# A change to a kernel

A Trainium2 kernel in raw Bass. Each change is traced through the code before it is run; then its result is given, and at the end why.

## The inputs

The reference program's inputs, by name, type and shape:

~~~text
x: float32 [4, 1024, 512]
cond_1024: float32 [4, 512]
mask_BxS_bf1: bool [4, 1024]
L0_cond_torus_dist: float32 [1, 1024, 1024]
L0_cond_ln1_g: float32 [512]
L0_cond_ln1_b: float32 [512]
L0_cond_Wqkv: float32 [512, 1536]
L0_cond_Wout: float32 [512, 512]
L0_cond_torus_scale: float32 [16]
L0_cond_ln2_g: float32 [512]
L0_cond_ln2_b: float32 [512]
L0_cond_W1: float32 [512, 2048]
L0_cond_b1: float32 [2048]
L0_cond_W2: float32 [2048, 512]
L0_cond_b2: float32 [512]
L0_cond_Wt: float32 [512, 1024]
L0_cond_bt: float32 [1024]
L1_cond_g1: float32 [512]
L1_cond_w_ada1: float32 [1024, 512]
L1_cond_b_ada1: float32 [1024]
L1_cond_w_qkv: float32 [1536, 512]
L1_cond_b_qkv: float32 [1536]
L1_cond_w_proj: float32 [512, 512]
L1_cond_b_proj: float32 [512]
L1_cond_g2: float32 [512]
L1_cond_w_ada2: float32 [1024, 512]
L1_cond_b_ada2: float32 [1024]
L1_cond_w_fc1: float32 [2048, 512]
L1_cond_b_fc1: float32 [2048]
L1_cond_w_fc2: float32 [512, 2048]
L1_cond_b_fc2: float32 [512]
~~~

## The kernel

This version passes the check below. Parts that the changes do not touch are left out, as marked.

~~~python
# ... lines 1 to 7 stand in the diff
HD = D // H
T = B * L
DC, FC, LT = D // P, F // P, L // P
BLK = 512
NBLK, TPB = T // BLK, BLK // P
NT = T // P
# ... lines 14 to 19 stand in the diff
        self.h, self.n, self.base = handle, 0, 0
    def up(self, by=1):
        self.n += by
        return self.h, by
class Engine:
    def __init__(self, e, own):
        self.e, self.own, self.seen = e, own, {}
    def wait_ge(self, sem, value):
        value += sem.base
        if value > self.seen.get(sem, 0):
            self.e.wait_ge(sem.h, value)
            self.seen[sem] = value
    def settle(self):
        self.wait_ge(self.own, self.own.n - self.own.base)
class Ring:
    def __init__(self, bufs):
        self.bufs, self.n, self.freed, self.at = bufs, 0, [()] * len(bufs), {}
    def take(self, eng, key, *freed):
        k = self.n % len(self.bufs)
        self.n += 1
        for sem, value in self.freed[k]:
            eng.wait_ge(sem, value)
        self.freed[k] = freed
        self.at[key] = self.bufs[k]
        return self.bufs[k]
class Loads:
    def __init__(self, bufs, sems):
        self.bufs, self.sems, self.n, self.freed, self.at = bufs, sems, 0, [()] * len(bufs), {}
    def take(self, eng, key, n_dma, *freed):
        k = self.n % len(self.bufs)
        self.n += 1
        for sem, value in self.freed[k]:
            eng.wait_ge(sem, value)
        self.freed[k] = freed
        self.at[key] = self.bufs[k], self.sems[k], self.sems[k].n - self.sems[k].base + 16 * n_dma
        return self.bufs[k], self.sems[k]
    def ready(self, eng, key):
        buf, sem, value = self.at[key]
        eng.wait_ge(sem, value)
        return buf
# ... lines 60 to 63 left out
        k, before = i % len(self.bufs), i // len(self.bufs)
# ... lines 65 to 70 left out
        for sem in self.sems:
# ... lines 72 to 77 left out
        self.sp = Engine(nc.sync, self.new_sem())
# ... lines 79 to 81 left out
class Stage:
    def __init__(self, K, name):
        self.K, self.nc, self.name, self.sems, self.n = K, K.nc, name, [], 0
# ... lines 85 to 92 left out
    def sem(self):
        s = self.K.spare.pop(0) if self.K.spare else self.K.new_sem()
        s.base = s.n
        self.sems.append(s)
        return s
    def sb(self, name, shape, dt=F32):
        return self.ctx.enter_context(self.nc.sbuf_tensor(f"{name}", shape, dt))
    def ps(self, name, shape, dt=F32):
        return self.ctx.enter_context(self.nc.psum_tensor(f"{name}", shape, dt))
# ... lines 102 to 105 left out
    def loads(self, name, n, shape, dt=F32):
        return Loads([self.sb(f"{name}{i}", shape, dt) for i in range(n)], [self.sem() for _ in range(n)])
    def stores(self, name, n, shape, dt=F32, n_dma=1):
        return Stores([self.sb(f"{name}{i}", shape, dt) for i in range(n)], [self.sem() for _ in range(n)], n_dma)
# ... lines 110 to 112 left out
def stage_qkv0(K):
    nc, a, pe, dve, act, pool, sp = K.nc, K.a, K.pe, K.dve, K.act, K.pool, K.sp
    with Stage(K, "A") as S:
        w_hi, w_lo = S.sb("wqkv_hi", [P, DC, 3 * D], F32R), S.sb("wqkv_lo", [P, DC, 3 * D], F32R)
        wtmp = S.loads("wtmpA", 2, [P, DC, D])
        xs = S.loads("xA", 3, [P, TPB, D])
        hT = S.sb("hT", [P, DC, BLK])
# ... lines 120 to 130 left out
        tp, mkr8 = S.sb("tp", [P, 2 * DC, B]), S.sb("mkr8", [B, L], U8)
        s_const, s_gelu, s_cond, s_ident, s_mod = S.sem(), S.sem(), S.sem(), S.sem(), S.sem()
        s_whi, s_wlo = S.sem(), S.sem()
        s_var, s_pow, s_x, s_turned, s_hT, s_hi, s_lo = (S.sem() for _ in range(7))
        s_mm, s_qhi, s_qlo, s_v = (S.sem() for _ in range(4))
        x_rows = a["x"].rearrange("b l d -> (b l) d")
        N_CONST = 7
        def load_x(i):
            x, s = xs.take(sp, i, 1, (s_turned, DC * (i + 1)))
            nc.sync.dma_start(x[:], x_rows[i * BLK:(i + 1) * BLK, :].rearrange("(t p) d -> p t d", p=P)).then_inc(*s.up(16))
        def load_w(j):
            t, s = wtmp.take(sp, j, 1, (s_wlo, j + 1))
            nc.sync.dma_start(t[:], a["L0_cond_Wqkv"][:, j * D:(j + 1) * D].rearrange("(c p) n -> p c n", p=P)).then_inc(*s.up(16))
        def sync_program():
            load_x(0)
            for dst, src in ((cT, a["condT"].rearrange("(c p) b -> p c b", p=P)), (wt, a["L0_cond_Wt"].rearrange("(c p) n -> p c n", p=P)),
                             (btT, a["L0_cond_bt_cols"]), (l1g, a["L0_cond_ln1_g_cols"]), (l1b, a["L0_cond_ln1_b_cols"]),
                             (K.ascale, a["L0_cond_torus_scale"].partition_broadcast(P)), (mkr8, a["mask"])):
                nc.sync.dma_start(dst[:], src).then_inc(*s_const.up(16))
# ... lines 150 to 169 left out
        def turn(i):
            x = xs.at[i][0]
            pe.wait_ge(s_x, i + 1)
            for c in range(DC):
                ps = ps_r.take(pe, ("turned", i, c), (s_hT, DC * i + c + 1))
                for t in range(TPB):
                    op = nc.tensor.transpose(ps[:, t * P:(t + 1) * P], x[:, t, c * P:(c + 1) * P], K.ident[:])
                op.then_inc(*s_turned.up())
        def tensor_program():
# ... lines 179 to 185 left out
            for i in range(NBLK):
                h, l = hi[i % 2], lo[i % 2]
                pe.wait_ge(s_lo, i + 1)
                for j in range(2 * DC + TPB):
                    if j == 6 and i + 1 < NBLK:
                        turn(i + 1)
                    if j < 2 * DC:
                        pe.wait_ge(s_wlo, j // DC + 1)
                        ps = ps_r.take(pe, ("mm", i, j), (s_qlo, 2 * DC * i + j + 1))
# ... lines 195 to 198 left out
                    else:
                        t = j - 2 * DC
                        pe.wait_ge(s_wlo, 3)
                        ps = ps_r.take(pe, ("mm", i, j), (s_v, TPB * i + t + 1))
# ... lines 203 to 207 left out
        def w_split_hi(j):
            t = wtmp.ready(act, j)
            nc.scalar.activation(w_hi[:, :, j * D:(j + 1) * D], t[:], ACT.Copy).then_inc(*s_whi.up())
# ... lines 211 to 214 left out
        def modulate(i):
# ... lines 216 to 218 left out
            for c in range(DC):
                act.wait_ge(s_turned, DC * i + c + 1)
                nc.scalar.activation(hT[:, c, :], ps_r.at["turned", i, c][:], ACT.Identity, bias=K.B0[:, c, b:b + 1],
                                     scale=K.G0[:, c, b:b + 1]).then_inc(*s_hT.up())
        def scalar_program():
            act.wait_ge(s_const, 16 * N_CONST)
# ... lines 225 to 229 left out
            for i in range(NBLK):
                for j in range(2 * DC):
# ... lines 232 to 235 left out
                    nc.scalar.activation(sg[:, 0, :], ps_r.at["mm", i, j][:], ACT.Copy,
                                         scale=-INV_SQRT_HD if j < DC else 1.0).then_inc(*s_qhi.up())
                for t in range(TPB):
                    vg = vst.room(act, TPB * i + t)
                    act.wait_ge(s_mm, (2 * DC + TPB) * i + 2 * DC + t + 1)
                    nc.scalar.activation(vg[:], ps_r.at["mm", i, 2 * DC + t][:], ACT.Copy).then_inc(*s_v.up())
        def stats(i):
            x = xs.ready(dve, i)
# ... lines 244 to 266 left out
        def low_half(i):
# ... lines 268 to 270 left out
            nc.vector.tensor_tensor(lo[i % 2][:], hT[:], hi[i % 2][:], ALU.subtract).then_inc(*s_lo.up())
        def vector_program():
            dve.wait_ge(s_ident, 1)
            nc.vector.tensor_copy(K.identb[:], K.ident[:]).then_inc(*dve.own.up())
# ... lines 275 to 277 left out
            dve.wait_ge(s_const, 16 * N_CONST)
# ... lines 279 to 303 left out
        def gpsimd_program():
            nc.gpsimd.memset(K.ident[:], 0.0).then_inc(*pool.own.up())
            nc.gpsimd.memset(K.ones[:], 1.0)
            nc.gpsimd.memset(K.mhalf[:], -0.5)
            nc.gpsimd.memset(K.round[:], ROUND).then_inc(*pool.own.up())
# ... lines 309 to 311 left out
            for i in range(NBLK):
                pool.wait_ge(s_var, i + 1)
                nc.gpsimd.tensor_tensor(wk[i % 2][:, 1, :], wk[i % 2][:, 0, :], K.mhalf[:], ALU.pow).then_inc(*s_pow.up())
                pool.wait_ge(s_hT, DC * (i + 1))
                if i >= 2:
                    pool.wait_ge(s_mm, (2 * DC + TPB) * (i - 1))
                nc.gpsimd.tensor_scalar(hi[i % 2][:], hT[:], 1.0, 1.0, ALU.mult, ALU.mult).then_inc(*s_hi.up())
# ... lines 319 to 324 left out
QW = L // 4
# ... lines 326 to 328 left out
N_TILES = N_HEADS * LT
def stage_attention(K, lay):
    nc, a, pe, dve, act, pool, sp = K.nc, K.a, K.pe, K.dve, K.act, K.pool, K.sp
    bias = lay == 0
# ... lines 333 to 335 left out
    with Stage(K, f"T{lay}") as S:
# ... lines 337 to 348 left out
        po = S.ps(f"po{n_}", [P, QW])
        s_score, s_min, s_exp, s_turn, s_pv, s_ov, s_ovT, s_rec, s_out = (S.sem() for _ in range(9))
        s_cp_act, s_cp_dve = S.sem(), S.sem()
        if bias:
            dist = S.sb("dist", [P, LT, L])
            s_dist = [S.sem() for _ in range(LT)]
# ... lines 355 to 453 left out
        def copy_turned(s, g, engine):
# ... lines 455 to 461 left out
            if engine is act:
                nc.scalar.activation(dst, src, ACT.Copy).then_inc(*s_cp_act.up())
# ... lines 464 to 473 left out
        def scalar_program():
            for s in range(0, N_TILES + V_LAG + 4, 2):
                n, t = divmod(s - V_LAG - LT, LT)
                for i in range(2):
                    if 0 <= s - 2 < N_TILES:
                        exponential(s - 2 + i)
                    if n >= 0 and t == 0 and i == 0:
# ... lines 481 to 483 left out
                        nc.scalar.activation(ov[n % 2][:], po[:], ACT.Copy).then_inc(*s_ov.up())
# ... lines 485 to 547 left out
def stage_attention1(K):
    nc, a, pe, dve, act, pool, sp = K.nc, K.a, K.pe, K.dve, K.act, K.pool, K.sp
    ROWS = 3 * HD
    NW, TAIL = N_TILES // 4, 7
    with Stage(K, "T1") as S:
# ... lines 553 to 564 left out
        po = S.ps("po1", [P, 2 * QW])
        s_neg, s_score, s_min, s_mm, s_mt, s_mr, s_st, s_exp, s_two, s_pv, s_sum = (S.sem() for _ in range(11))
        s_row = [S.sem() for _ in range(2)]
        s_ov, s_turn, s_rec, s_out = (S.sem() for _ in range(4))
# ... lines 569 to 642 left out
        def turn_minima(n):
            ps = pst_r.take(pe, ("min", n), (s_mr, n + 1))
            pe.wait_ge(s_mm, n + 1)
            nc.tensor.transpose(ps[0:2 * LT, 0:P], mm[n % 2][:].bitcast(F32).rearrange("p a t -> p (a t)"), K.ident[:]).then_inc(*s_mt.up())
# ... lines 647 to 781 left out
    nc, a, pe, dve, act, pool, sp = K.nc, K.a, K.pe, K.dve, K.act, K.pool, K.sp
    outer = ExitStack()
    with outer:
        sb = lambda name, shape, dt=F32: outer.enter_context(nc.sbuf_tensor(name, shape, dt))
# ... lines 786 to 790 left out
def stage_outproj(K, w1h, w1l, w2h, w2l, raw_b):
    nc, a, pe, dve, act, pool, sp = K.nc, K.a, K.pe, K.dve, K.act, K.pool, K.sp
    with Stage(K, "C") as S:
# ... lines 794 to 796 left out
        o_l, x_l = S.loads("oC", 3, [P, D]), S.loads("xC", 5, [P, D])
# ... lines 798 to 802 left out
        hT = [S.sb(f"hTC{i}", [P, DC, P]) for i in range(2)]
# ... lines 804 to 807 left out
        s_To, s_oh, s_ol, s_mm, s_x, s_bn, s_ag, s_rs, s_xh, s_Tx, s_hT, s_hi, s_lo, s_xb = (S.sem() for _ in range(14))
        TAIL = 9
# ... lines 810 to 814 left out
        def load_w(j):
            src, _, _, kc, n = pieces_w[j]
            buf, s = raw.take(sp, j, 1, (s_wlo, j + 1))
            nc.sync.dma_start(buf[:].rearrange("p (c n) -> p c n", n=n), src.rearrange("(c p) n -> p c n", p=P)).then_inc(*s.up(16))
        def split_hi(j):
            _, hi_w, _, _, n = pieces_w[j]
            buf = raw.ready(act, j)
            nc.scalar.activation(hi_w, buf[:].rearrange("p (c n) -> p c n", n=n), ACT.Copy).then_inc(*s_whi.up())
        def split_lo(j):
            _, hi_w, lo_w, _, n = pieces_w[j]
# ... lines 825 to 877 left out
        def turn_h(i):
            ps = px_r.take(pe, i, (s_hT, i + 1))
            pe.wait_ge(s_xh, i + 1)
            for c in range(DC):
                op = nc.tensor.transpose(ps[:, c * P:(c + 1) * P], xh[i % 2][:, c * P:(c + 1) * P], K.ident[:])
            op.then_inc(*s_Tx.up())
# ... lines 884 to 891 left out
        def o_high(i):
            act.wait_ge(s_To, i + 1)
            if i >= 2:
                act.wait_ge(s_mm, i - 1)
            nc.scalar.activation(oh[i % 2][:], po_r.at[i][:].rearrange("p (c t) -> p c t", t=P), ACT.Copy).then_inc(*s_oh.up())
        def affine(i):
# ... lines 898 to 900 left out
            act.wait_ge(s_Tx, i + 1)
            for c in range(DC):
                op = nc.scalar.activation(hT[i % 2][:, c, :], px_r.at[i][:, c * P:(c + 1) * P], ACT.Identity,
                                          bias=b2[:, c:c + 1], scale=g2[:, c:c + 1])
            op.then_inc(*s_hT.up())
        def h_high(i):
            buf = hi.room(act, i)
            act.wait_ge(s_hT, i + 1)
            nc.scalar.activation(buf[:], hT[i % 2][:], ACT.Copy).then_inc(*s_hi.up())
# ... lines 910 to 927 left out
        def h_low(i):
            buf = lo.room(dve, i)
            dve.wait_ge(s_hi, i + 1)
            nc.vector.tensor_tensor(buf[:], hT[i % 2][:], hi.of(i)[0][:], ALU.subtract).then_inc(*s_lo.up())
# ... lines 932 to 935 left out
        def normalise(i):
            t = st[i % 8]
            dve.wait_ge(s_rs, i + 1)
            if i >= 2:
                dve.wait_ge(s_Tx, i - 1)
# ... lines 941 to 963 left out
        def inverse_root(i):
# ... lines 965 to 975 left out
            nc.gpsimd.tensor_tensor(r, r, w, ALU.mult).then_inc(*s_rs.up())
        def gpsimd_program():
            pool.wait_ge(s_vec, 48)
            for i in range(NT):
                inverse_root(i)
                buf = xb.room(pool, i)
                nc.gpsimd.tensor_tensor(buf[:], x_l.at[i][0][:], b2b[:], ALU.add).then_inc(*s_xb.up())
# ... lines 983 to 987 left out
def stage_fc0(K, w1h, w1l, w2h, w2l, raw_b):
    nc, a, pe, dve, act, pool, sp = K.nc, K.a, K.pe, K.dve, K.act, K.pool, K.sp
    LAG = 2
    with Stage(K, "M") as S:
        raw = Loads(raw_b, [S.sem() for _ in range(2)])
# ... lines 993 to 998 left out
        s_bpb, s_xb, s_xbst = S.sem(), S.sem(), S.sem()
# ... lines 1000 to 1010 left out
        s_f1, s_gf, s_gh, s_gl, s_f2, s_x2, s_xst = (S.sem() for _ in range(7))
        s_asum, s_tot, s_totr, s_tern, s_raw, s_cn, s_cT, s_cq, s_ada, s_emb, s_embr = (S.sem() for _ in range(11))
# ... lines 1013 to 1019 left out
        at = {}
# ... lines 1021 to 1103 left out
        def store_x2b(i, t):
            sp.wait_ge(s_xb, TPB * i + t + 1)
            nc.sync.dma_start(K.x2b_s[rows_of(i, t), :], xb2[:]).then_inc(*s_xbst.up(16))
        def fc1(u):
# ... lines 1108 to 1113 left out
            op.then_inc(*s_f1.up())
        def fc2(u):
            i, f = divmod(u, FC)
            h, l = gh[u % 3], gl[u % 3]
            pe.wait_ge(s_gl, u + 1)
            for t in range(TPB):
                if f == 0:
                    pe.wait_ge(s_x2, TPB * (i - 1) + t + 1 if i else 0)
                for n, (x, w) in enumerate(((h, w2h), (h, w2l), (l, w2h))):
                    op = nc.tensor.matmul(pacc[t][:], x[:, t * P:(t + 1) * P], w[:, f, :], start=f == 0 and n == 0, stop=f == FC - 1 and n == 2)
                op.then_inc(*s_f2.up())
        def tensor_work(kind, i, n, c, piece):
            if kind == "mean":
                q = [m for _, m in TERN_ORDER].index(n)
                pe.wait_ge(s_asum, sum(len(pieces(m)) for _, m in TERN_ORDER[:q + 1]))
# ... lines 1129 to 1156 left out
        def scalar_program():
            act.wait_ge(s_b1, 16)
            for u in range(N_STEP):
                f = u % FC
                act.wait_ge(s_f1, u + 1)
                if u >= 2:
                    act.wait_ge(s_gl, u - 1)
                nc.scalar.activation(gf[u % 2][:], pf_r.at[u][:], ACT.Gelu_apprx_tanh, bias=b1T[:, f:f + 1]).then_inc(*s_gf.up())
                if u >= 3:
                    act.wait_ge(s_f2, TPB * (u - 2))
                act.wait_ge(s_gf, u + 1)
                nc.scalar.activation(gh[u % 3][:], gf[u % 2][:], ACT.Copy).then_inc(*s_gh.up())
# ... lines 1169 to 1220 left out
        def with_bias(i, t):
# ... lines 1222 to 1226 left out
            nc.vector.tensor_tensor(xb2[:], x_l.at[i, t][0][:], bpb[:], ALU.add).then_inc(*s_xb.up())
        def vector_program():
# ... lines 1229 to 1244 left out
            for u in range(N_STEP + LAG):
                if u < N_STEP:
                    dve.wait_ge(s_gh, u + 1)
                    if u >= 3:
                        dve.wait_ge(s_f2, TPB * (u - 2))
                    nc.vector.tensor_tensor(gl[u % 3][:], gf[u % 2][:], gh[u % 3][:], ALU.subtract).then_inc(*s_gl.up())
                i, f = divmod(u - LAG, FC)
                if u >= LAG and f == FC - 1:
                    for t in range(TPB):
                        x = x_l.ready(dve, (i, t))
                        dve.wait_ge(s_f2, TPB * (u - LAG) + t + 1)
# ... lines 1256 to 1267 left out
def bias_rows(K, S, name, n, s_raw, s_split, s_row):
    nc, dve, sp = K.nc, K.dve, K.sp
# ... lines 1270 to 1284 left out
    def place():
        sp.wait_ge(s_split, 1)
        for row, (_, piece) in enumerate(PIECES):
# ... lines 1288 to 1290 left out
def inverse_pieces(K, rc, left, sc, winv, s_rc):
# ... lines 1292 to 1300 left out
    nc.gpsimd.tensor_tensor(rc[:, 5:6], left, rc[:, 3:4], ALU.subtract).then_inc(*s_rc.up())
def load_ada(K, S, i, s_g, s_b):
    nc, sp = K.nc, K.sp
# ... lines 1304 to 1308 left out
    def ready(b, s_G):
        K.pool.wait_ge(s_g, 16)
        K.pool.wait_ge(s_b[b], 32)
        nc.gpsimd.tensor_tensor(G[:, b, :], G[:, b, :], gg[:], ALU.mult).then_inc(*s_G.up())
    return G, Sh, load, ready
def stage_qkv1(K):
    nc, a, pe, dve, act, pool, sp = K.nc, K.a, K.pe, K.dve, K.act, K.pool, K.sp
    with Stage(K, "D") as S:
        wq, winv = S.sb("wtqkv", [P, DC, 3 * D], BF16), S.sb("winvD", [P, 1])
        x_l = S.loads("xD", 8, [P, D])
        xn, jx = [S.sb(f"xnD{i}", [P, D]) for i in range(4)], [S.sb(f"jxD{i}", [P, D]) for i in range(2)]
        junk = S.sb("sqD", [P, D])
        xq = [S.sb(f"xqD{i}", [P, D], BF16) for i in range(2)]
        xT = [S.sb(f"xTD{i}", [P, DC + 1, P], BF16) for i in range(2)]
# ... lines 1323 to 1327 left out
        px = S.ps("pxD", [P, 2 * D], BF16)
        pr, pT = {w: S.ps(f"p{w}D", [P, D]) for w in "qkv"}, {w: S.ps(f"pT{w}D", [P, DC, P]) for w in "qk"}
        s_w, s_g, s_braw, s_split, s_row, s_winv, s_G = (S.sem() for _ in range(7))
        s_ada = [S.sem() for _ in range(B)]
        s_sq, s_rs, s_xg, s_xn, s_sx, s_jx, s_dq, s_rc, s_xq, s_Tx, s_xT, s_v = (S.sem() for _ in range(12))
        s_m, s_e, s_T, s_hi, s_lo = ({w: S.sem() for w in "qkv"} for _ in range(5))
        TAIL = 8
        factor = {"q": -INV_SQRT_HD, "k": 1.0}
        brow, load_bias, split_bias, place_bias = bias_rows(K, S, "D", 3 * D, s_braw, s_split, s_row)
        def col(i, c):
            return sm[i % 16][:, c:c + 1]
        def load_x(i):
            x, s = x_l.take(sp, i, 1, (s_xg, i + 1), (s_sq, i + 1))
# ... lines 1341 to 1343 left out
        def sync_program():
# ... lines 1345 to 1352 left out
            for s in range(NT + TAIL):
# ... lines 1354 to 1370 left out
        def turn_x(i):
            pe.wait_ge(s_xq, i + 1)
            pe.wait_ge(s_rc, i + 1)
            if i >= 1:
                pe.wait_ge(s_xT, i)
            for c in range(DC):
                nc.tensor.transpose(px[:, c * P:(c + 1) * P], xq[i % 2][:, c * P:(c + 1) * P], K.identb[:])
            nc.tensor.transpose(px[:, D:D + P], rc[i % 2][:], K.identb[:]).then_inc(*s_Tx.up())
        def project(i, w):
            pe.wait_ge(s_xT, i + 1)
# ... lines 1381 to 1383 left out
            for d in range(DC):
                nc.tensor.matmul(pr[w][:], xT[i % 2][:, d, :], wq[:, d, cols], start=d == 0, stop=False)
            nc.tensor.matmul(pr[w][:], xT[i % 2][:, DC, :], brow[:, cols], start=False, stop=True).then_inc(*s_m[w].up())
        def turn_row(i, w):
# ... lines 1388 to 1390 left out
            for c in range(DC):
                op = nc.tensor.transpose(pT[w][:, c, :], row[w][i % 2][:, c * P:(c + 1) * P], K.ident[:])
            op.then_inc(*s_T[w].up())
        def tensor_program():
            pe.wait_ge(s_w, 16)
            pe.wait_ge(s_row, 48)
            for s in range(NT + TAIL):
# ... lines 1398 to 1407 left out
        def square(i):
            x = x_l.ready(act, i)
            if i >= 16:
                act.wait_ge(s_v, i - 15)
            act.wait_ge(s_sq, i)
            nc.scalar.activation(junk[:], x[:], ACT.Square, accum_out=col(i, 3)).then_inc(*s_sq.up())
        def round_x(i):
            act.wait_ge(s_sx, i + 1)
            if i >= 2:
                act.wait_ge(s_xq, i - 1)
            nc.scalar.activation(jx[i % 2][:], xn[i % 4][:], ACT.Identity, scale=col(i, 8), bias=K.round[:]).then_inc(*s_jx.up())
        def copy_xT(i):
            act.wait_ge(s_Tx, i + 1)
            if i >= 2:
                act.wait_ge(s_m["v"], i - 1)
            nc.scalar.activation(xT[i % 2][:], px[:, 0:D + P].rearrange("p (c q) -> p c q", q=P), ACT.Copy).then_inc(*s_xT.up())
        def scale_row(i, w):
# ... lines 1425 to 1428 left out
            nc.scalar.activation(row[w][i % 2][:], pr[w][:], ACT.Copy, scale=col(i, 9)).then_inc(*s_e[w].up())
        def high_half(i, w):
            buf, t = st[w].room(act, i // TPB), i % TPB
            act.wait_ge(s_T[w], i + 1)
            nc.scalar.activation(buf[:, 0, :, t * P:(t + 1) * P], pT[w][:], ACT.Copy, scale=factor[w]).then_inc(*s_hi[w].up())
        def scalar_program():
            for s in range(NT + TAIL):
# ... lines 1436 to 1448 left out
        def times_g(i):
            b = i * P // L
            x = x_l.ready(dve, i)
            dve.wait_ge(s_G, b + 1)
            if i >= 4:
                dve.wait_ge(s_jx, i - 3)
            nc.vector.tensor_tensor(xn[i % 4][:], x[:], G[:, b, :], ALU.mult).then_inc(*s_xg.up())
        def normalise(i):
            dve.wait_ge(s_rs, i + 1)
            dve.wait_ge(s_xg, i + 1)
            nc.vector.scalar_tensor_tensor(xn[i % 4][:], xn[i % 4][:], col(i, 5), Sh[:, i * P // L, :], ALU.mult, ALU.add).then_inc(*s_xn.up())
        def quantise(i):
            dve.wait_ge(s_jx, i + 1)
            if i >= 2:
                dve.wait_ge(s_Tx, i - 1)
            nc.vector.tensor_scalar(xq[i % 2][:], jx[i % 2][:], ROUND, 127.0, ALU.subtract, ALU.min).then_inc(*s_xq.up())
# ... lines 1465 to 1469 left out
        def largest(i):
            dve.wait_ge(s_xn, i + 1)
            nc.vector.tensor_reduce(col(i, 7), xn[i % 4][:], AX.X, ALU.max, apply_absolute_value=True).then_inc(*dve.own.up())
        def scale_v(i):
# ... lines 1474 to 1476 left out
            nc.vector.tensor_scalar(buf[:], pr["v"][:], col(i, 9), 1.0, ALU.mult, ALU.mult).then_inc(*s_v.up())
        def step(i):
            dve.settle()
            nc.vector.tensor_scalar(col(i, 7), col(i, 7), Q_EPS, 1.0 / 127.0, ALU.max, ALU.mult).then_inc(*dve.own.up())
            dve.settle()
            nc.vector.reciprocal(col(i, 8), col(i, 7)).then_inc(*s_sx.up())
        def vector_program():
            nc.vector.reciprocal(winv[:], K.wmean[:, 0:1]).then_inc(*s_winv.up())
            for s in range(NT + TAIL):
# ... lines 1486 to 1489 left out
                if 0 <= s - 2 < NT:
                    quantise(s - 2)
# ... lines 1492 to 1502 left out
        def inverse_root(i):
            v, r, t = col(i, 4), col(i, 5), col(i, 6)
            pool.wait_ge(s_sq, i + 1)
            nc.gpsimd.tensor_scalar(v, col(i, 3), 1.0 / D, RMS_EPS, ALU.mult, ALU.add).then_inc(*pool.own.up())
# ... lines 1507 to 1513 left out
            nc.gpsimd.tensor_tensor(r, r, t, ALU.mult).then_inc(*s_rs.up())
        def gpsimd_program():
# ... lines 1516 to 1519 left out
            for s in range(NT + TAIL):
                if 0 <= s - 2 < NT:
                    i = s - 2
                    pool.wait_ge(s_sx, i + 1)
                    nc.gpsimd.tensor_scalar(col(i, 9), col(i, 7), K.wmean[:, 0:1], 1.0, ALU.mult, ALU.mult).then_inc(*s_dq.up())
                    if i >= 2:
                        pool.wait_ge(s_Tx, i - 1)
                    inverse_pieces(K, rc[i % 2], col(i, 10), col(i, 8), winv[:], s_rc)
                if s < NT:
                    if s % LT == 0:
                        ready_b(s // LT, s_G)
                    inverse_root(s)
        sync_program()
        tensor_program()
        vector_program()
        scalar_program()
        gpsimd_program()
def stage_mlp1(K):
    nc, a, pe, dve, act, pool, sp = K.nc, K.a, K.pe, K.dve, K.act, K.pool, K.sp
    with Stage(K, "F") as S:
        wp, w1, w2 = S.sb("wtproj", [P, DC, D], BF16), S.sb("wtfc1", [P, DC, F], BF16), S.sb("wtfc2", [P, FC, D], BF16)
        bf2, winv = S.sb("bf2", [P, D]), S.sb("winv", [P, 1])
# ... lines 1542 to 1572 stand in the diff
        brow, load_bias, split_bias, place_bias = bias_rows(K, S, "F", F, s_b1, s_split, s_row)
        load_tile(0)
        nc.sync.dma_start(wp[:], K.tern_s["proj"].rearrange("(c p) n -> p c n", p=P)).then_inc(*s_wp.up(16))
        G, Sh, load_b, ready_b = load_ada(K, S, 2, s_g, s_ada)
        def sync_program():
            load_b(0)
            load_tile(1)
            load_bias(a["L1_cond_b_fc1"])
            nc.sync.dma_start(w1[:], K.tern_s["fc1"].rearrange("(c p) n -> p c n", p=P)).then_inc(*s_w1.up(16))
            load_tile(2)
            nc.sync.dma_start(bf2[:], a["L1_cond_b_fc2"].partition_broadcast(P)).then_inc(*s_bf2.up(16))
            place_bias()
# ... lines 1585 to 1607 stand in the diff
            pe.wait_ge(s_oT, i + 1)
            if i >= 1:
                pe.wait_ge(s_x3, i)
            for d in range(DC):
                op = nc.tensor.matmul(pp[:], oT[i % 2][:, d, :], wp[:, d, :], start=d == 0, stop=d == DC - 1)
            op.then_inc(*s_pp.up())
# ... lines 1614 to 1629 stand in the diff
                cols = slice((2 * n + g) * D, (2 * n + g + 1) * D)
                for d in range(DC):
# ... lines 1632 to 1682 stand in the diff
            nc.scalar.activation(junk[:], x3[i % 4][:], ACT.Square, accum_out=col(i, 3)).then_inc(*s_sq.up())
# ... lines 1684 to 1696 stand in the diff
            if i >= 3:
                act.wait_ge(s_hq, i - 2)
            nc.scalar.activation(h[i % 3][:, 2 * n * D:2 * (n + 1) * D], pw[n][:], ACT.Gelu, scale=col(i, 9)).then_inc(*(s_ga, s_gb)[n].up())
        def round_h(i):
# ... lines 1701 to 1711 stand in the diff
                    round_o(s)
                if 0 <= s - 1 < NT:
                    copy_oT(s - 1)
                if 0 <= s - 4 < NT:
                    round_h(s - 4)
                if 0 <= s - 3 < NT:
# ... lines 1718 to 1733 stand in the diff
            dve.settle()
            nc.vector.tensor_scalar(col(i, c), col(i, c), Q_EPS, 1.0 / 127.0, ALU.max, ALU.mult).then_inc(*dve.own.up())
            dve.settle()
            return nc.vector.reciprocal(col(i, c + 1), col(i, c))
        def largest_o(i):
            o = o_l.ready(dve, i)
            if i >= 12:
                dve.wait_ge(s_y, i - 11)
            largest(o[:], col(i, 0))
        def quantise(dst, src):
            return nc.vector.tensor_scalar(dst[:], src[:], ROUND, 127.0, ALU.subtract, ALU.min)
        def residual(i):
            x = x_l.ready(dve, i)
            dve.wait_ge(s_pp, i + 1)
            dve.wait_ge(s_dqo, i + 1)
            if i >= 4:
                dve.wait_ge(s_xb, i - 3)
                dve.wait_ge(s_sq, i - 3)
            nc.vector.scalar_tensor_tensor(x3[i % 4][:], pp[:], col(i, 2), x[:], ALU.mult, ALU.add).then_inc(*s_x3.up())
        def times_g(i):
            b = i * P // L
# ... lines 1755 to 1761 stand in the diff
            dve.wait_ge(s_xg, i + 1)
            nc.vector.scalar_tensor_tensor(xn[i % 3][:], xn[i % 3][:], col(i, 5), Sh[:, i * P // L, :], ALU.mult, ALU.add).then_inc(*dve.own.up())
        def largest_h(i, n):
            dve.wait_ge((s_ga, s_gb)[n], i + 1)
            largest(h[i % 3][:, 2 * n * D:2 * (n + 1) * D], col(i, 12 + 2 * n))
        def step_h(i):
            dve.settle()
            nc.vector.tensor_scalar(col(i, 12), col(i, 12), col(i, 14), 1.0, ALU.max, ALU.mult).then_inc(*dve.own.up())
# ... lines 1770 to 1780 stand in the diff
                    largest_o(s)
                if 0 <= s - 6 < NT:
# ... lines 1783 to 1800 stand in the diff
                    step(s, 0).then_inc(*s_so.up())
                if 0 <= s - 5 < NT:
                    step_h(s - 5)
                if 0 <= s - 3 < NT:
                    i = s - 3
                    normalise(i)
                if 0 <= s - 7 < NT:
                    output(s - 7)
                if 0 <= s - 3 < NT:
# ... lines 1810 to 1823 stand in the diff
                if s == 1:
                    split_bias()
        def scale(i, dst, src, m):
            return nc.gpsimd.tensor_scalar(col(i, dst), col(i, src), K.wmean[:, m:m + 1], 1.0, ALU.mult, ALU.mult)
        def inverse_root(i):
            v, r, t = col(i, 4), col(i, 5), col(i, 6)
            pool.wait_ge(s_sq, i + 1)
            nc.gpsimd.tensor_scalar(v, col(i, 3), 1.0 / D, RMS_EPS, ALU.mult, ALU.add).then_inc(*pool.own.up())
            pool.settle()
            nc.gpsimd.tensor_tensor(r, v, K.mhalf[:, 0:1], ALU.pow).then_inc(*pool.own.up())
            pool.settle()
            nc.gpsimd.tensor_scalar(t, r, r, v, ALU.mult, ALU.mult).then_inc(*pool.own.up())
            pool.settle()
            nc.gpsimd.tensor_scalar(t, t, -0.5, 1.5, ALU.mult, ALU.add).then_inc(*pool.own.up())
# ... lines 1838 to 1846 stand in the diff
                    i = s - 4
                    pool.wait_ge(s_sx, i + 1)
                    scale(i, 9, 7, 2).then_inc(*s_dqx.up())
                    if i >= 2:
                        pool.wait_ge(s_Tx, i - 1)
                    inverse_pieces(K, rc[i % 2], col(i, 10), col(i, 8), winv[:], s_rc)
                    pool.wait_ge(s_bf2, 16)
                    buf = xo.room(pool, i)
                    pool.wait_ge(s_xq, i + 1)
                    nc.gpsimd.tensor_tensor(buf[:], x3[i % 4][:], bf2[:], ALU.add).then_inc(*s_xb.up())
                if 0 <= s - 3 < NT:
                    if (s - 3) % LT == 0:
                        ready_b((s - 3) // LT, s_G)
                    inverse_root(s - 3)
                if s < NT:
                    pool.wait_ge(s_so, s + 1)
                    scale(s, 2, 0, 1).then_inc(*s_dqo.up())
                if 0 <= s - 5 < NT:
                    i = s - 5
                    pool.wait_ge(s_sh, i + 1)
                    scale(i, 15, 12, 3).then_inc(*s_dqh.up())
# ... lines 1868 to 1872 left out
def build_program(nc, a, out):
    top = ExitStack()
    with top:
        K = Kernel(nc, top, a, out)
        def scratch(name, shape, dt=F32):
            return nc.dram_tensor(name, shape, dt, kind="Internal").ap()
        K.qk_s = {(w, p): scratch(f"s_{w}{p}", (D, T)) for w in "qk" for p in ("hi", "lo")}
        K.v_s, K.o_s = scratch("s_v", (T, D)), scratch("s_o", (T, D))
        K.x1_s, K.x2_s, K.x2b_s = (scratch("s_" + n, (T, D)) for n in ("x1", "x2", "x2b"))
        K.h2_s = {p: scratch(f"s_h2{p}", (D, T)) for p in ("hi", "lo")}
        K.tern_s = {n: scratch("s_t" + n, SHAPE[n], BF16) for n in ("qkv", "proj", "fc1", "fc2")}
        K.emb_s = {i: scratch(f"s_emb{i}", (B, 2, D)) for i in (1, 2)}
        sb = lambda name, shape, dt=F32: top.enter_context(nc.sbuf_tensor(name, shape, dt))
        K.ident, K.identb, K.ones = sb("ident", [P, P]), sb("identb", [P, P], BF16), sb("ones", [P, P])
        K.G0, K.B0, K.ascale = sb("G0", [P, DC, B]), sb("B0", [P, DC, B]), sb("ascale", [P, H])
        K.cpad, K.mhalf = sb("cpad", [B, L], F32R), sb("mhalf", [P, TPB])
        K.round, K.wmean = sb("round", [P, 1]), sb("wmean", [P, 6])
# ... lines 1890 to 1895 left out
def kernel(**inputs):
# ... lines 1897 to 1901 left out
    for w in ("qkv", "proj", "fc1", "fc2", "ada1", "ada2"):
# ... lines 1903 to 1906 left out
    arrays["mask"] = np.ascontiguousarray(inputs["mask_BxS_bf1"]).view(np.uint8)
# ... lines 1908 to 1916 left out
~~~

## The check

Each version is built for the chip and then run in the instruction-level simulator with its race detector on. The run must end, and the outputs must be finite and agree with the reference within bounds. A version can fail by a data race, a semaphore race, a deadlock, NaN or inf, wrong values, a read of memory that it has not written, or a refusal by the build. The simulator fills memory that was never written with NaN and refuses most reads of bytes that still belong to an earlier tile.

## Change 1, to the kernel above

~~~diff
--- before.py
+++ after.py
@@ -1,7 +1,7 @@
 from contextlib import ExitStack
 import concourse.bass as bass
 from concourse import mybir
-F32, F32R, BF16, U8 = mybir.dt.float32, mybir.dt.float32r, mybir.dt.bfloat16, mybir.dt.uint8
+F32, F32R, BF16, F16, U8 = mybir.dt.float32, mybir.dt.float32r, mybir.dt.bfloat16, mybir.dt.float16, mybir.dt.uint8
 ACT, ALU, AX = mybir.ActivationFunctionType, mybir.AluOpType, mybir.AxisListType
 P = 128
 B, L, D, H, F = 4, 1024, 512, 16, 2048
@@ -14,6 +14,7 @@
 INV_SQRT_HD = float(HD) ** -0.5
 LN_EPS, RMS_EPS, Q_EPS = 1e-5, 1e-6, 1e-5
 ROUND = 12582912.0
+ROUND16 = 1536.0
 NEG = 1e30
 class Sem:
     def __init__(self, handle):
@@ -1542,31 +1543,32 @@
         o_l, x_l = S.loads("oF", 3, [P, D]), S.loads("xF", 4, [P, D])
         x3 = [S.sb(f"x3F{i}", [P, D]) for i in range(4)]
         xo = S.stores("xoF", 8, [P, D])
-        jo, jx = [S.sb(f"joF{i}", [P, D]) for i in range(2)], [S.sb(f"jxF{i}", [P, D]) for i in range(2)]
         junk = S.sb("sqF", [P, D])
         xn = [S.sb(f"xnF{i}", [P, D]) for i in range(3)]
-        oq, xq = [S.sb(f"oqF{i}", [P, D], BF16) for i in range(2)], [S.sb(f"xqF{i}", [P, D], BF16) for i in range(2)]
+        oq, xq = [S.sb(f"oqF{i}", [P, D], F16) for i in range(2)], [S.sb(f"xqF{i}", [P, D], F16) for i in range(2)]
         oT, xT = [S.sb(f"oTF{i}", [P, DC, P], BF16) for i in range(2)], [S.sb(f"xTF{i}", [P, DC + 1, P], BF16) for i in range(2)]
         rc = [S.sb(f"rcF{i}", [P, P], BF16) for i in range(2)]
         sm = [S.sb(f"smF{i}", [P, 16]) for i in range(12)]
         h = [S.sb(f"hF{i}", [P, F]) for i in range(3)]
         hq = [S.sb(f"hqF{i}", [P, F], BF16) for i in range(2)]
-        hT = [S.sb(f"hTF{i}", [P, FC, P], BF16) for i in range(2)]
+        hT = S.loads("hTF", 3, [P, FC, P], BF16)
+        ident16, off = S.sb("ident16", [P, P], F16), S.sb("off16", [P, 2])
+        s_const, s_id16 = S.sem(), S.sem()
         pw = [S.ps(f"pwF{i}", [P, 2 * D]) for i in range(2)]
-        px, ph = S.ps("pxF", [P, 2 * D], BF16), S.ps("phF", [P, 2 * D], BF16)
+        px, po = S.ps("pxF", [P, 2 * D], BF16), S.ps("poF", [P, 2 * D], BF16)
         pp, p2 = S.ps("ppF", [P, D]), S.ps("p2F", [P, D])
         s_wp, s_w1, s_b1, s_w2, s_g, s_winv, s_split, s_row, s_bf2 = (S.sem() for _ in range(9))
         s_ada = [S.sem() for _ in range(B)]
-        s_so, s_jo, s_oq, s_To, s_oT, s_pp, s_x3, s_sq, s_rs, s_xb, s_G = (S.sem() for _ in range(11))
-        s_xg, s_sx, s_jx, s_rc, s_xq, s_Tx, s_xT, s_f1, s_ga, s_gb = (S.sem() for _ in range(10))
-        s_sh, s_jh, s_hq, s_Th, s_hT, s_f2, s_y, s_dqo, s_dqx, s_dqh = (S.sem() for _ in range(10))
+        s_so, s_oq, s_To, s_oT, s_pp, s_x3, s_sq, s_rs, s_xb, s_G = (S.sem() for _ in range(10))
+        s_xg, s_sx, s_rc, s_xq, s_Tx, s_xT, s_rT, s_f1, s_ga, s_gb = (S.sem() for _ in range(10))
+        s_sh, s_jh, s_hq, s_f2, s_y, s_dqo, s_dqx, s_dqh = (S.sem() for _ in range(8))
         out_rows = K.out.rearrange("b l d -> (b l) d")
         TAIL = 8
         def col(i, c):
             return sm[i % 12][:, c:c + 1]
         def load_tile(i):
             rows = slice(i * P, (i + 1) * P)
-            o, s = o_l.take(sp, i, 1, (s_jo, i + 1))
+            o, s = o_l.take(sp, i, 1, (s_oq, i + 1))
             nc.sync.dma_start(o[:], K.o_s[rows, :]).then_inc(*s.up(16))
             x, s = x_l.take(sp, i, 1, (s_x3, i + 1))
             nc.sync.dma_start(x[:], K.x2b_s[rows, :]).then_inc(*s.up(16))
@@ -1585,23 +1587,27 @@
             nc.sync.dma_start(w2[:], K.tern_s["fc2"].rearrange("(c p) n -> p c n", p=P)).then_inc(*s_w2.up(16))
             for b in range(1, B):
                 load_b(b)
-            for s in range(NT + TAIL):
-                if s + 3 < NT:
-                    load_tile(s + 3)
-                if 0 <= s - 7 < NT:
-                    i = s - 7
+            for s in range(NT + TAIL + 1):
+                if 0 <= s - 8 < NT:
+                    i = s - 8
                     buf, sem = xo.of(i)
                     sp.wait_ge(s_y, i + 1)
                     nc.sync.dma_start(out_rows[i * P:(i + 1) * P, :], buf[:]).then_inc(*sem.up(16))
+                if 0 <= s - 6 < NT:
+                    i = s - 6
+                    buf, sem = hT.take(sp, i, 1, (s_f2, i + 1))
+                    sp.wait_ge(s_hq, i + 1)
+                    nc.sync.dma_start_transpose(buf[:], hq[i % 2][:]).then_inc(*sem.up(16))
+                if s + 3 < NT:
+                    load_tile(s + 3)
             xo.done(sp)
         def turn_o(i):
+            pe.wait_ge(s_id16, 1)
             pe.wait_ge(s_oq, i + 1)
             if i >= 1:
                 pe.wait_ge(s_oT, i)
-            if i >= 2:
-                pe.wait_ge(s_xT, i - 1)
             for c in range(DC):
-                op = nc.tensor.transpose(px[:, c * P:(c + 1) * P], oq[i % 2][:, c * P:(c + 1) * P], K.identb[:])
+                op = nc.tensor.transpose(po[:, c * P:(c + 1) * P].bitcast(F16), oq[i % 2][:, c * P:(c + 1) * P], ident16[:])
             op.then_inc(*s_To.up())
         def project(i):
             pe.wait_ge(s_wp, 16)
@@ -1614,16 +1620,17 @@
         def turn_x(i):
             pe.wait_ge(s_xq, i + 1)
             pe.wait_ge(s_rc, i + 1)
-            pe.wait_ge(s_oT, min(i + 2, NT))
             if i >= 1:
                 pe.wait_ge(s_xT, i)
+                pe.wait_ge(s_rT, i)
             for c in range(DC):
-                nc.tensor.transpose(px[:, c * P:(c + 1) * P], xq[i % 2][:, c * P:(c + 1) * P], K.identb[:])
+                nc.tensor.transpose(px[:, c * P:(c + 1) * P].bitcast(F16), xq[i % 2][:, c * P:(c + 1) * P], ident16[:])
             nc.tensor.transpose(px[:, D:D + P], rc[i % 2][:], K.identb[:]).then_inc(*s_Tx.up())
         def fc1(i, n):
             pe.wait_ge(s_w1, 16)
             pe.wait_ge(s_row, 48)
             pe.wait_ge(s_xT, i + 1)
+            pe.wait_ge(s_rT, i + 1)
             if i >= 1:
                 pe.wait_ge((s_ga, s_gb)[n], i)
             for g in range(2):
@@ -1632,51 +1639,40 @@
                     nc.tensor.matmul(pw[n][:, g * D:(g + 1) * D], xT[i % 2][:, d, :], w1[:, d, cols], start=d == 0, stop=False)
                 op = nc.tensor.matmul(pw[n][:, g * D:(g + 1) * D], xT[i % 2][:, DC, :], brow[:, cols], start=False, stop=True)
             op.then_inc(*s_f1.up())
-        def turn_h(i, g):
-            pe.wait_ge(s_hq, i + 1)
-            if 2 * i + g >= 1:
-                pe.wait_ge(s_hT, 2 * i + g)
-            for c in range(8):
-                op = nc.tensor.transpose(ph[:, c * P:(c + 1) * P], hq[i % 2][:, (8 * g + c) * P:(8 * g + c + 1) * P], K.identb[:])
-            op.then_inc(*s_Th.up())
-        def fc2(i, g):
+        def fc2(i):
             pe.wait_ge(s_w2, 16)
-            pe.wait_ge(s_hT, 2 * i + g + 1)
-            if i >= 1 and g == 0:
+            buf = hT.ready(pe, i)
+            if i >= 1:
                 pe.wait_ge(s_y, i)
-            for c in range(8 * g, 8 * g + 8):
-                op = nc.tensor.matmul(p2[:], hT[i % 2][:, c, :], w2[:, c, :], start=c == 0, stop=c == FC - 1)
+            for c in range(FC):
+                op = nc.tensor.matmul(p2[:], buf[:, c, :], w2[:, c, :], start=c == 0, stop=c == FC - 1)
             op.then_inc(*s_f2.up())
         def tensor_program():
             for s in range(NT + TAIL):
-                if 0 <= s - 4 < NT:
-                    turn_h(s - 4, 0)
                 if 0 <= s - 2 < NT:
                     turn_x(s - 2)
-                if 0 <= s - 5 < NT:
-                    fc2(s - 5, 1)
                 if s < NT:
                     turn_o(s)
+                if 0 <= s - 5 < NT:
+                    fc2(s - 5)
                 if 0 <= s - 2 < NT:
                     fc1(s - 2, 0)
-                if 0 <= s - 4 < NT:
-                    turn_h(s - 4, 1)
                 if s < NT:
                     project(s)
                 if 0 <= s - 2 < NT:
                     fc1(s - 2, 1)
-                if 0 <= s - 4 < NT:
-                    fc2(s - 4, 0)
         def round_o(i):
+            act.wait_ge(s_const, 1)
             act.wait_ge(s_so, i + 1)
             if i >= 2:
-                act.wait_ge(s_oq, i - 1)
-            nc.scalar.activation(jo[i % 2][:], o_l.at[i][0][:], ACT.Identity, scale=col(i, 1), bias=K.round[:]).then_inc(*s_jo.up())
+                act.wait_ge(s_To, i - 1)
+            nc.scalar.activation(oq[i % 2][:], o_l.at[i][0][:], ACT.Identity, scale=col(i, 1), bias=off[:, 0:1]).then_inc(*s_oq.up())
         def copy_oT(i):
             act.wait_ge(s_To, i + 1)
             if i >= 2:
                 act.wait_ge(s_pp, i - 1)
-            nc.scalar.activation(oT[i % 2][:], px[:, 0:D].rearrange("p (c q) -> p c q", q=P), ACT.Copy).then_inc(*s_oT.up())
+            nc.scalar.activation(oT[i % 2][:], po[:, 0:D].bitcast(F16).rearrange("p (c q) -> p c q", q=P), ACT.Identity,
+                                 bias=off[:, 1:2]).then_inc(*s_oT.up())
         def square(i):
             act.wait_ge(s_x3, i + 1)
             act.wait_ge(s_sq, i)
@@ -1684,13 +1680,14 @@
         def round_x(i):
             act.wait_ge(s_sx, i + 1)
             if i >= 2:
-                act.wait_ge(s_xq, i - 1)
-            nc.scalar.activation(jx[i % 2][:], xn[i % 3][:], ACT.Identity, scale=col(i, 8), bias=K.round[:]).then_inc(*s_jx.up())
+                act.wait_ge(s_Tx, i - 1)
+            nc.scalar.activation(xq[i % 2][:], xn[i % 3][:], ACT.Identity, scale=col(i, 8), bias=off[:, 0:1]).then_inc(*s_xq.up())
         def copy_xT(i):
             act.wait_ge(s_Tx, i + 1)
             if i >= 2:
                 act.wait_ge(s_f1, 2 * (i - 1))
-            nc.scalar.activation(xT[i % 2][:], px[:, 0:D + P].rearrange("p (c q) -> p c q", q=P), ACT.Copy).then_inc(*s_xT.up())
+            nc.scalar.activation(xT[i % 2][:, 0:DC, :], px[:, 0:D].bitcast(F16).rearrange("p (c q) -> p c q", q=P), ACT.Identity,
+                                 bias=off[:, 1:2]).then_inc(*s_xT.up())
         def gelu(i, n):
             act.wait_ge(s_f1, 2 * i + n + 1)
             act.wait_ge(s_dqx, i + 1)
@@ -1701,11 +1698,6 @@
             act.wait_ge(s_sh, i + 1)
             act.wait_ge(s_gb, i + 1)
             nc.scalar.activation(h[i % 3][:], h[i % 3][:], ACT.Identity, scale=col(i, 13), bias=K.round[:]).then_inc(*s_jh.up())
-        def copy_hT(i, g):
-            act.wait_ge(s_Th, 2 * i + g + 1)
-            if i >= 2:
-                act.wait_ge(s_f2, 2 * (i - 1))
-            nc.scalar.activation(hT[i % 2][:, 8 * g:8 * g + 8, :], ph[:].rearrange("p (c q) -> p c q", q=P), ACT.Copy).then_inc(*s_hT.up())
         def scalar_program():
             for s in range(NT + TAIL):
                 if s < NT:
@@ -1718,16 +1710,12 @@
                     gelu(s - 3, 0)
                 if 0 <= s - 2 < NT:
                     round_x(s - 2)
-                if 0 <= s - 5 < NT:
-                    copy_hT(s - 5, 1)
                 if 0 <= s - 1 < NT:
                     square(s - 1)
                 if 0 <= s - 3 < NT:
                     gelu(s - 3, 1)
                 if 0 <= s - 2 < NT:
                     copy_xT(s - 2)
-                if 0 <= s - 4 < NT:
-                    copy_hT(s - 4, 0)
         def largest(src, dst):
             nc.vector.tensor_reduce(dst, src, AX.X, ALU.max, apply_absolute_value=True).then_inc(*dve.own.up())
         def step(i, c):
@@ -1755,7 +1743,7 @@
             dve.wait_ge(s_G, b + 1)
             dve.wait_ge(s_x3, i + 1)
             if i >= 3:
-                dve.wait_ge(s_jx, i - 2)
+                dve.wait_ge(s_xq, i - 2)
             nc.vector.tensor_tensor(xn[i % 3][:], x3[i % 4][:], G[:, b, :], ALU.mult).then_inc(*s_xg.up())
         def normalise(i):
             dve.wait_ge(s_rs, i + 1)
@@ -1770,11 +1758,17 @@
             step(i, 12).then_inc(*s_sh.up())
         def output(i):
             dve.wait_ge(s_xb, i + 1)
-            dve.wait_ge(s_f2, 2 * (i + 1))
+            dve.wait_ge(s_f2, i + 1)
             dve.wait_ge(s_dqh, i + 1)
             buf = xo.of(i)[0]
             nc.vector.scalar_tensor_tensor(buf[:], p2[:], col(i, 15), buf[:], ALU.mult, ALU.add).then_inc(*s_y.up())
+        def copy_pieces(i):
+            dve.wait_ge(s_xT, i + 1)
+            if i >= 2:
+                dve.wait_ge(s_f1, 2 * (i - 1))
+            nc.vector.tensor_copy(xT[i % 2][:, DC, :], px[:, D:D + P]).then_inc(*s_rT.up())
         def vector_program():
+            nc.vector.tensor_copy(ident16[:], K.ident[:]).then_inc(*s_id16.up())
             nc.vector.reciprocal(winv[:], K.wmean[:, 2:3]).then_inc(*s_winv.up())
             for s in range(NT + TAIL):
                 if s < NT:
@@ -1783,18 +1777,14 @@
                     i = s - 6
                     dve.wait_ge(s_jh, i + 1)
                     if i >= 2:
-                        dve.wait_ge(s_Th, 2 * (i - 1))
+                        hT.ready(dve, i - 2)
                     quantise(hq[i % 2], h[i % 3]).then_inc(*s_hq.up())
-                if 0 <= s - 4 < NT:
-                    i = s - 4
-                    dve.wait_ge(s_jx, i + 1)
-                    if i >= 2:
-                        dve.wait_ge(s_Tx, i - 1)
-                    quantise(xq[i % 2], jx[i % 2]).then_inc(*s_xq.up())
                 if 0 <= s - 5 < NT:
                     largest_h(s - 5, 0)
                 if 0 <= s - 3 < NT:
                     times_g(s - 3)
+                if 0 <= s - 4 < NT:
+                    copy_pieces(s - 4)
                 if 0 <= s - 5 < NT:
                     largest_h(s - 5, 1)
                 if s < NT:
@@ -1810,14 +1800,6 @@
                     i = s - 3
                     dve.settle()
                     largest(xn[i % 3][:], col(i, 7))
-                if 0 <= s - 1 < NT:
-                    i = s - 1
-                    dve.wait_ge(s_jo, i + 1)
-                    if i >= 2:
-                        dve.wait_ge(s_To, i - 1)
-                    quantise(oq[i % 2], jo[i % 2]).then_inc(*s_oq.up())
-                if 0 <= s - 3 < NT:
-                    i = s - 3
                     step(i, 7).then_inc(*s_sx.up())
                 if 0 <= s - 2 < NT:
                     residual(s - 2)
@@ -1838,9 +1820,12 @@
             pool.settle()
             nc.gpsimd.tensor_tensor(r, r, t, ALU.mult).then_inc(*s_rs.up())
         def gpsimd_program():
+            nc.gpsimd.memset(off[:, 0:1], ROUND16).then_inc(*pool.own.up())
+            nc.gpsimd.memset(off[:, 1:2], -ROUND16).then_inc(*s_const.up())
             for buf in rc:
                 nc.gpsimd.memset(buf[:], 0.0).then_inc(*pool.own.up())
             pool.settle()
+            pool.wait_ge(s_const, 1)
             pool.wait_ge(s_winv, 1)
             for s in range(NT + TAIL):
                 if 0 <= s - 4 < NT:
~~~

### Trace

1. Hunks in order.
- Header: `F16` and `ROUND16 = 1536.0` added.
- Buffers: `jo`, `jx` go. `oq`, `xq` become F16. `hT` becomes a 3-slot `S.loads`. `ident16`, `off`, `s_const`, `s_id16` are new.
- PSUM and semaphores: `ph` is replaced by `po`. `s_jo`, `s_jx`, `s_Th`, `s_hT` go, `s_rT` comes.
- `load_tile`: `o_l` is freed by `s_oq`.
- SP loop: one more trip, store at `s - 8`, DMA transpose of `hq` at `s - 6`, load last.
- PE: `turn_o` into `po`, `turn_x` into `px` as F16, `turn_h` gone, `fc2` whole.
- ACT: `round_o`/`round_x` write F16; `copy_oT`/`copy_xT` subtract 1536; `copy_hT` gone.
- DVE: two quantises gone; `copy_pieces` and the `ident16` copy new; `output` waits `s_f2` at `i + 1`.
- Pool: two memsets of `off`.

2. Space. PSUM: `pw` is 2 x 4096 bytes, four banks; `px` and `po` are 1024 x 2 = 2048 bytes each, two; `pp`, `p2` two. The total is eight, the same as with `ph`. SBUF per partition: `jo`, `jx` release 4 x 2048 = 8192; one more `hT` slot takes 16 x 128 x 2 = 4096; `ident16` takes 256 and `off` 8. Usage falls.

3. Arithmetic. `scale=col(i, 1), bias=off[:, 0:1]` gives 1536 + v with |v| near 127 at most, so 1409 to 1663. In fp16 the range 1024 to 2048 has spacing 1, so the write rounds to an integer, and 1536 is even, keeping tie parity. Is the lost `min 127` a fault? The scale is 127 over the clamped maximum, so a rounding-level excess still goes to 127. The sum is first rounded in fp32 (spacing about 1.2e-4), so a rare near-tie flips by one quantum; that is small against the quantisation itself. Subtracting 1536 leaves integers that bf16 holds exactly.

4. PE operand types. `nc.tensor.transpose(po[...].bitcast(F16), oq..., ident16[:])` has F16 in and out, the same width as the BF16 tile. The Trainium skill's PSUM page says a transpose writes its input dtype uncast, and that 2-byte elements land properly with unit step and even runs; 128-wide runs at even starts satisfy that. It never accumulates, so F16 and BF16 transposes sharing `px` do not mix sums. Closed.

5. New constants. `ident16` is written first in `vector_program`, from `K.ident`, with `s_id16`; `turn_o(0)` waits `s_id16, 1`. Does `turn_x` lack it? At s = 2 PE has already passed `turn_o(0)`. `off[:, 0:1]` increments only `pool.own`, while ACT waits `s_const`, raised by the second memset. Can column 0 still be unwritten? Both memsets use the same partitions, each core takes its share in program order, and the second completes only when all cores have finished; the first is therefore behind it. `round_o(0)` waits before any use, and `copy_oT`, `round_x`, `copy_xT` come later on ACT.

6. `oq`, `xq`, `o_l`. `round_o(2)` waits `s_To >= 1`, so `oq[0]` has been transposed. `round_x(2)` waits `s_Tx >= 1`. `load_tile(3)` reuses slot 0 after `s_oq >= 1`; `largest_o(0)` finished before `s_so`, on which `round_o(0)` waited. `times_g(3)` waits `s_xq >= 1`, covering ACT's read of `xn[0]`. Pool's x3 read still waits `s_xq`, which follows `s_sx` and hence the residual's write of `x3`.

7. `px` and `xT`. ACT reads columns 0:512 and DVE reads D:D+P of the same bank. Do they collide? `copy_pieces` has `dve.wait_ge(s_xT, i + 1)`, so DVE starts after ACT finishes. `turn_x(i)` waits both `s_xT, i` and `s_rT, i` before rewriting the bank. `fc1` waits both too; both writers of `xT[i % 2]` wait `s_f1` at 2(i-1), so `fc1(i - 2)` is over. `po` has its own bank: `turn_o(i)` waits `s_oT, i`, and the removed cross-waits belonged to sharing `px`.

8. The DMA transpose. Source `hq[i % 2]` is [128, 2048] BF16, destination `buf` is [128, 16, 128] in SBUF; issuing is from SP. The Trainium skill's DMA page asks for HWDGE, 2-byte dtype, SBUF destination and partitions a multiple of 16: all hold. Only SP issues transposes here, so the page's two-stream corruption does not arise. `fc2` needs `buf[p, c, q] = hq[q, 128c + p]`, the natural block reading of a three-dimensional output; the builder's exact treatment of that shape is not printed.

9. Hazards around it. Slot i % 3 is rewritten after `s_f2 >= i - 2`, so `fc2(i - 3)` is done. `hq[i % 2]` is rewritten after `hT.ready(dve, i - 2)`, the full 16 of that slot's semaphore. Can DVE's wait meet a later increment? For slot 0: DVE waits 16 before `hq(2)`; transpose 3 waits `s_hq >= 4`, later on DVE. Thus the second increment is ordered behind that wait. PE's wait is ordered by `s_f2`. `fc2` rewrites `p2` after `s_y >= i`, and `output` waits `s_f2 >= i + 1`.

10. Deadlock, start: PE trip 2 has `turn_x(0)`, needing `xq(0)` and `rc(0)`. DVE trip 3 produces `s_sx = 1`, ACT trip 2 then rounds, and Pool trip 4 makes `rc(0)` after its trip 3, which needs only DVE trip 3. DVE trip 3 residual(1) needs `project(1)` of PE trip 1, before `turn_x(0)`. DVE trip 4 `copy_pieces(0)` follows ACT trip 2's `copy_xT(0)`; ACT needs no DVE trip 4 for it.

11. Deadlock, middle, s = 20. PE trip 20 `fc2(15)` needs SP trip 21's transpose, needing `hq(15)` at DVE trip 21. DVE through trip 20 needs `project(18)` (PE trip 18), `fc2(13)` for `output(13)` (PE trip 18), and `copy_xT(16)` (ACT trip 18). ACT trip 19 `round_h(15)` needs `step_h(15)` of DVE trip 20. SP trip 20 `load_tile(23)` needs `residual(19)` at DVE trip 21, after `hq(15)`; but SP trip 21's transpose stands behind that load. `residual(19)` needs `project(19)` of PE trip 19, which is before the blocked PE trip 20. `project(19)` needs `fc1(17, 0)`, hence `copy_pieces(17)`, at DVE trip 21 ahead of the residual, and `copy_oT(19)` early in ACT trip 20. ACT trip 19's `copy_xT(17)` needs `turn_x(17)` of PE trip 19 and `rc(17)` of Pool trip 21, whose predecessors need DVE trip 20. The chain ends; no cycle.

12. Last trips. SP runs s to 40, so store 31 goes out at s = 40; transpose 31 at s = 37; `hq(31)` at DVE 37; `fc2(31)` at PE 36; `output(31)` at DVE 38. Pool trip 36's `xo.room` of tile 32 does not exist; room for tile 31 needs store 23 at SP trip 31, which precedes it. All are within range.

13. Forecast. No certain fault was found. The riskiest new access is the transpose reading `hq` and filling `hT`; `sp.wait_ge(s_hq, i + 1)`, the slot's `s_f2` and `hT.ready` order it. The remaining doubt is the builder's acceptance of the 3-D destination, and next the near-tie flips. A pass is the forecast.

Verdict before the run: it passes the check (chance of passing: 77 in 100).

### Result

The version passed the check. It also gave the right result on a Trainium2 chip.

## Why change 1 passed

A near version failed with a data race:

~~~text
PsumBankConflict: PSUM bank conflict (core 0): Activation READ(pxF) and the earlier DVE READ(pxF) both use PSUM bank 4, partitions 0-31, and nothing orders them: the earlier instruction is DVE instruction #3670 and engine Activation is only synchronized with DVE instructions through #3667.
Prior Instruction I-46663 : DVE TensorCopy wait:S[s28]>=901 out=[dt.bfloat16@xTF0_set+512:[[640, 128], [1, 128]]] in=[dt.bfloat16@pxF_set+512:[[1024, 128], [1, 128]]]  update:S[s30]++1
[cut]
~~~

From that version to this one:

~~~diff
--- before.py
+++ after.py
@@ -1764,5 +1764,5 @@
             nc.vector.scalar_tensor_tensor(buf[:], p2[:], col(i, 15), buf[:], ALU.mult, ALU.add).then_inc(*s_y.up())
         def copy_pieces(i):
-            dve.wait_ge(s_Tx, i + 1)
+            dve.wait_ge(s_xT, i + 1)
             if i >= 2:
                 dve.wait_ge(s_f1, 2 * (i - 1))
~~~

The likeliest break was `px`, whose pieces are now read by a second engine. ACT's `copy_xT` reads `px[:, 0:D]` and DVE's `copy_pieces` reads `px[:, D:D + P]`. The tile is 1024 BF16, 2048 bytes, so both reads lie in one bank on all partitions. The PSUM page states the rule: two engines in one bank and quadrant collide, reads against reads included, even at disjoint columns.

`dve.wait_ge(s_xT, i + 1)` starts DVE only after ACT's copy has completed. For the next tile, `pe.wait_ge(s_rT, i)` in `turn_x` holds back the rewrite, and so ACT's next read, until DVE is done.

The near version waited `s_Tx` instead. `turn_x(i)` then released both readers at once. Its message names a DVE TensorCopy from `pxF_set+512` to `xTF0_set+512`, which is `copy_pieces` with `xT[0]`, against an Activation read of `pxF` in bank 4. The ACT instruction is not printed; it is likely `copy_xT` of the same tile, since later tiles are ordered through `s_rT`. Before the change one ACT instruction read `px[:, 0:D + P]`, so no second reader of the pieces existed.

The trace in hindsight. The forecast was right, and step 7 decided it: it asked whether the two reads of `px` collide and closed on `s_xT`, with `s_rT` for the rewrite.

Step 12 is false in "store 31 goes out at s = 40": `s - 8` equals 31 at s = 39, and trip 40 issues nothing. Step 10 is false in "which needs only DVE trip 3": Pool trip 3 also waits `s_sq` from ACT's `square(0)`, and `ready_b` waits the loads behind `s_g` and `s_ada`. Neither touches the verdict.

The other counts stand on recount. The result settles the 3-D transpose destination and the near-tie doubt for these inputs. Step 8 rested on unprinted builder behaviour there.

To carry over. When one engine's read of a PSUM tile is split between ACT and DVE, check that one reader waits for the other and that the next PE write waits for both, since even reads of disjoint columns in one bank collide.
